# A change to a kernel

A Trainium2 kernel in raw Bass. Each change is traced through the code before it is run; then its result is given, and at the end why.

## The inputs

From the reference program:

~~~python
kernel_name = 'mk_xattn_ffn_d1_seqx_r8_363d4e'
~~~

The reference program's inputs, by name, type and shape:

~~~text
x: float32 [8, 128, 128]
ctx_1024: float32 [8, 128, 128]
L0_xattn_Wq: float32 [128, 128]
L0_xattn_bq: float32 [128]
L0_xattn_Wk: float32 [128, 128]
L0_xattn_bk: float32 [128]
L0_xattn_Wv: float32 [128, 128]
L0_xattn_bv: float32 [128]
L0_xattn_Wo: float32 [128, 128]
L0_xattn_bo: float32 [128]
L0_ffn_wq: float32 [128, 128]
L0_ffn_wk: float32 [128, 128]
L0_ffn_wv: float32 [128, 128]
L0_ffn_wo: float32 [128, 128]
L0_ffn_w1: float32 [128, 512]
L0_ffn_w2: float32 [512, 128]
L0_ffn_w3: float32 [128, 512]
L0_ffn_attn_norm_w: float32 [128]
L0_ffn_ff_norm_w: float32 [128]
L0_ffn_moe_norm_w: float32 [128]
L0_ffn_router_w: float32 [128, 8]
L0_ffn_ew1: float32 [8, 128, 128]
L0_ffn_ew2: float32 [8, 128, 128]
L0_ffn_ew3: float32 [8, 128, 128]
~~~

## The kernel

This version passes the check below. Parts that the changes do not touch are left out, as marked.

~~~python
from contextlib import ExitStack
import concourse.bass as bass
from concourse import mybir
F32 = mybir.dt.float32
F32R = mybir.dt.float32r
BF16 = mybir.dt.bfloat16
ALU = mybir.AluOpType
ACT = mybir.ActivationFunctionType
AX_X = mybir.AxisListType.X
P = 128
D = 128
H = 16
DK = D // H
# ... lines 14 to 17 left out
SCALE = 1.0 / float(DK) ** 0.5
MASKED = -1e30
# ... lines 20 to 25 stand in the diff
ROWS = ("bo", "attn_w", "ff_w", "moe_w")
def build(nc, x, ctxT, proj_a, proj_b, proj_c, row_vectors, gate, up_w_in, down, out):
    B = x.shape[0]
    NI = 2 * B
    NP = B // 2
    NC = B // 4
    NJ = FF // P + NE
    ND = FF // P
    with ExitStack() as ctx:
        def sb(name, shape, dt=F32):
            return ctx.enter_context(nc.sbuf_tensor(name, shape, dt))
        def pb(name, shape, dt=F32):
            return ctx.enter_context(nc.psum_tensor(name, shape, dt))
        def sem(name):
            return ctx.enter_context(nc.semaphore(name))
# ... lines 41 to 48 left out
        inT = sb("inT", [P, 2, 2 * P])
        xn2T_hi = sb("xn2T_hi", [P, B * P], F32R)
# ... lines 51 to 70 stand in the diff
        junk = sb("junk", [P, D])
        stats = sb("stats", [P, 2, B, 6])
# ... lines 73 to 77 left out
        rr = sb("rr", [P, 3, B])
        half_neg = sb("half_neg", [P, B])
# ... lines 80 to 87 stand in the diff
        pb_sb = sb("pb_sb", list(proj_b.shape))
        pc_sb = sb("pc_sb", list(proj_c.shape))
        wq, wk = pa_sb[:, 0:D], pa_sb[:, D:2 * D]
        bq_sb, bk_sb = pa_sb[:, 2 * D:2 * D + 1], pa_sb[:, 2 * D + 1:2 * D + 2]
# ... lines 92 to 98 left out
        rows = {name: rows_sb[:, n, :] for n, name in enumerate(ROWS)}
        gate_w = sb("gate_w", [P, NJ * P])
        up_w = sb("up_w", [P, NJ * P])
# ... lines 102 to 105 left out
        down_w = sb("down_w", [P, NJ, D])
# ... lines 107 to 110 left out
        before = sb("before", [P, NE, NE])
        gates = sb("gates", [P, NC, NE, 4])
        sil = sb("sil", [P, 2, 4 * P])
        g_buf = sb("g_buf", [P, 3, 4 * P])
# ... lines 115 to 121 stand in the diff
        gates_dram = nc.dram_tensor("gates_dram", (NC, 4 * NE, P), F32, kind="Internal").ap()
        s_ps = pb("s_ps", [P, 8 * P])
        t_ps = pb("t_ps", [P, 8 * P])
# ... lines 125 to 128 left out
        hu_ps = [s_ps, t_ps]
# ... lines 130 to 133 left out
        ld_pa = sem("ld_pa")
        ld_pb = sem("ld_pb")
        ld_pc = sem("ld_pc")
        ld_rows = sem("ld_rows")
        ld_up = sem("ld_up")
# ... lines 139 to 150 stand in the diff
        pool_chain = sem("pool_chain")
        dve_chain = sem("dve_chain")
# ... lines 153 to 156 left out
        ln2_stats = sem("ln2_stats")
        ln2_rstd = sem("ln2_rstd")
# ... lines 159 to 169 stand in the diff
        max_done = sem("max_done")
# ... lines 171 to 174 left out
        neg_in = [sem("neg_in0"), sem("neg_in1")]
        sk_ready = sem("sk_ready")
        exp_done = sem("exp_done")
        masked = sem("masked")
        pv_done = sem("pv_done")
        o_out = sem("o_out")
        l_in = [sem("l_in0"), sem("l_in1")]
        rec_done = sem("rec_done")
        on_done = sem("on_done")
# ... lines 184 to 186 left out
        ss_a = sem("ss_a")
# ... lines 188 to 215 left out
        y2_ready = sem("y2_ready")
# ... lines 217 to 222 left out
        def pair_of(i):
            return (i % B) // 2, slice(P * (i % 2), P * (i % 2 + 1))
        SLOTS = NI + GAP + 8
        def item_at(slot):
            if 0 <= slot < B:
                return slot
            return slot - GAP if B + GAP <= slot < NI + GAP else None
        def cross_at(slot):
            i = item_at(slot)
            return i if i is not None and i < B else None
        def self_at(slot):
            i = item_at(slot)
            return i if i is not None and i >= B else None
# ... lines 236 to 246 stand in the diff
            for place in range(2):
                for kind, table in (("x", X_OF), ("kq", KQ_OF), ("v", V_OF)):
                    if (n, place) in table:
                        ROUNDS.append((kind, table[n, place]))
        rank = {which: n for n, which in enumerate(ROUNDS)}
        def x_bank(f):
            return x_ps if f == 1 else f_ps
        def k_bank(f):
            return (o_ps, m_ps)[f][:, 0:2 * P] if f < 2 else f_ps[:, 0:2 * P]
        def q_bank(f):
            return (t_ps[:, 0:2 * P], o_ps[:, 2 * P:4 * P])[f] if f < 2 else f_ps[:, 2 * P:4 * P]
        def max_bank(u):
            return t_ps if u in (1, 3) else s_ps
        def max_bank_read(u):
            return (u - 1 if u < 4 else 3 if u == 4 else u)
# ... lines 262 to 268 stand in the diff
                 NI + GAP + 4: (6, 7), NI + GAP + 5: (8, 9), NI + GAP + 6: (10, 11), NI + GAP + 7: (12, 13)}
# ... lines 270 to 275 stand in the diff
        block = ctx.enter_context(nc.Block())
        @block.sync
        def _(sp):
            x_v = x.rearrange("b s d -> s b d")
            for n, (lo, hi) in enumerate(((0, 2), (2, 4), (4, B))):
                sp.dma_start(x_sb[:, lo:hi, :], x_v[:, lo:hi, :]).then_inc(ld_x[n], 16)
                sp.dma_start(ctxT_sb[:, P * lo:P * hi], ctxT[:, P * lo:P * hi]).then_inc(ld_ctx[n], 16)
            sp.dma_start(rows_sb[:, :, :].rearrange("p r d -> p (r d)"),
# ... lines 284 to 316 stand in the diff
            def gates_in(c):
                sp.wait_ge(gT_out, 16 * (c + 1))
                if c:
                    sp.wait_ge(pv_done, 2 * NI)
                for e in range(0, NE, 4):
# ... lines 322 to 332 stand in the diff
                for t in range(2):
                    sp.wait_ge(y_ready, 4 * c + 2 * t + 2)
                    b = 4 * c + 2 * t
                    sp.dma_start(out.rearrange("b s d -> s b d")[:, b:b + 2, :], y_out[:, b:b + 2, :])\
                        .then_inc(stored, 16)
            sp.wait_ge(stored, 16 * 2 * NC)
        @block.gpsimd
        def _(pool):
# ... lines 341 to 345 left out
            pool.memset(ones_bf[:, :], 1.0).then_inc(consts, 1)
            pool.memset(ident[:, :], 0.0).then_inc(c_zero, 1)
            pool.memset(half_neg[:, :], -0.5).then_inc(c_zero, 1)
# ... lines 349 to 355 stand in the diff
            def rstd1(p):
                pool.wait_ge(ln_stats, 2 * (p + 1))
                t = slice(2 * p, 2 * p + 2)
                link(pool.tensor_scalar(ve[:, 0, t], mv[:, 0, t, 1], 1.0, EPS, ALU.mult, ALU.add))
                pool.tensor_tensor(rstd[:, 0, t], ve[:, 0, t], half_neg[:, t], ALU.pow).then_inc(ln_rstd, 1)
            def split_x(f):
                pool.wait_ge(xT_sb, f + 1)
                c, src = pair_cols(f - NP), inT[:, f % 2, :]
                link(pool.tensor_scalar(xn2T_hi[:, c], src, 1.0, 0.0, ALU.mult, ALU.add))
# ... lines 365 to 372 left out
            def split_weights(j):
                c = cols(j)
                if j == 0:
                    pool.wait_ge(ld_up, 32)
# ... lines 377 to 380 left out
            def rstd2(b):
# ... lines 382 to 384 left out
            def rms(kind, t):
                link(pool.tensor_scalar(ms[:, kind, t], ss[:, kind, t], 1.0 / D, EPS, ALU.mult, ALU.add))
                return pool.tensor_tensor(rr[:, kind, t], ms[:, kind, t], half_neg[:, t], ALU.pow)
            def mask_probs(i, half):
                pool.wait_ge(exp_done, 2 * i + half + 1)
                h = 8 * (1 - half)
# ... lines 391 to 393 left out
            def normalise(i):
# ... lines 395 to 401 stand in the diff
                                   ALU.subtract, ALU.mult).then_inc(ln2_ready, 1)
            def ln1_apply(p):
                pool.wait_ge(ln_rstd, p + 1)
                for b in (2 * p, 2 * p + 1):
                    pool.tensor_scalar(xn[:, b, :], x_sb[:, b, :], mv[:, 0, b, 0:1], rstd[:, 0, b:b + 1],
                                       ALU.subtract, ALU.mult).then_inc(ln1_ready, 1)
            def set_ones(half):
                pool.wait_ge(v_zero, half + 1)
# ... lines 410 to 419 stand in the diff
                link(pool.memset(before[:, :, :], 1.0))
                pool.affine_select(out=before[:, :, :], in_=before[:, :, :], compare_op=ALU.is_gt, fill=0.0,
                                   base=0, pattern=[[1, NE], [-1, NE]], channel_multiplier=0).then_inc(consts, 1)
            def clear_v():
                pool.memset(v_aug[:, B // 2:, :, :], 0.0).then_inc(v_zero, 1)
            def add_bo(p):
# ... lines 426 to 428 left out
                for b in (2 * p, 2 * p + 1):
                    pool.tensor_tensor(x_sb[:, b, :], x_sb[:, b, :], bo2[:, :], ALU.add).then_inc(xbo_ready, 1)
            def rstd_a(i):
                pool.wait_ge(ss_a, i - B + 1)
                rms(0, slice(i - B, i - B + 1)).then_inc(rr_a, 1)
            def add_x2(i):
# ... lines 435 to 442 stand in the diff
                ln1_apply(p)
            clear_v()
# ... lines 445 to 456 stand in the diff
                    split_weights(j)
                at(split_h, H_OF.get((n - 1, 1)))
                at(split_h, H_OF.get((n, 0)))
# ... lines 460 to 465 left out
        @block.scalar
# ... lines 467 to 502 stand in the diff
                if f == 0:
# ... lines 504 to 506 left out
                n = P + NE if f >= NP else P
                src = f_ps[:, 0:2 * n].rearrange("p (t c) -> p t c", t=2)
                if f >= NP:
                    act.wait_ge(pv_done, 2 * (b + 2))
# ... lines 511 to 517 stand in the diff
                act.wait_ge(h_full, p + 1)
                if p >= 2:
                    act.wait_ge(hsplit, p - 1)
                act.copy(hT[:, p % 2, :], o_ps[:, 0:2 * P]).then_inc(hT_sb, 1)
            def evac_round(n, place):
                at(evac_x, X_OF.get((n, place)))
                at(evac_kq, KQ_OF.get((n, place)))
                at(evac_v, V_OF.get((n, place)))
                at(evac_h, H_OF.get((n, place)))
            def exps(i, half):
                act.wait_ge(sk_ready, 2 * i + half + 1)
                if i >= 2:
                    act.wait_ge(pv_done, 2 * (i - 2) + half + 1)
# ... lines 531 to 533 left out
            def take_maxrow(i):
                act.wait_ge(maxT_ready, i + 1)
                if i >= 2:
                    act.wait_ge(neg_in[i % 2], 16 * (i // 2))
                act.copy(maxrow[:, i % 2, :], x_ps[0:2 * H, 0:P]).then_inc(maxrow_ready, 1)
            def evac_o(i):
                act.wait_ge(pv_done, 2 * (i + 1))
                if i >= 2:
                    act.wait_ge(on_done, i - 1)
                act.copy(o_sb[:, i % 2, :], o_ps[:, 0:2 * P]).then_inc(o_out, 1)
            def attn_out(i):
                b = i - B
                act.wait_ge(wo_ready, i + 1)
# ... lines 547 to 556 stand in the diff
                               rt[:, 2 + c].rearrange("p t e -> p (t e)"), ACT.Exp).then_inc(rt_exp, 1)
            def take_gateT(c):
                act.wait_ge(gT_full, c + 1)
                act.copy(gateT[:, c, :], f_ps[0:4 * NE, 0:P]).then_inc(gT_sb, 1)
# ... lines 561 to 565 left out
            def square(kind, src, done, c, t):
                if 4 * c + t:
                    act.wait_ge(done, 4 * c + t)
                act.activation(junk[:, :], src[:, t, :], ACT.Square,
# ... lines 570 to 576 stand in the diff
                for t in range(4):
                    square(2, moe, ss_m, c, t)
            def dense_squares(c):
# ... lines 580 to 582 left out
                act.copy(f_sb[:, :, :].rearrange("p t d -> p (t d)"), d_ps[:, :]).then_inc(dense_sb, 1)
# ... lines 584 to 587 left out
            def ff_block(J):
                c, n = divmod(J, NJ)
                silu(J)
                if n == NE + 2:
# ... lines 592 to 615 stand in the diff
                ff_block(J)
            dense_squares(NC - 1)
        @block.tensor
        def _(pe):
            def round_x(f):
                src, ready = (xn, ln1_ready) if f < NP else (xn2, ln2_ready)
                pe.wait_ge(ready, 2 * (f % NP) + 2)
                if f >= 2:
                    pe.wait_ge(*front_read("x", f))
                for t in range(2):
                    mm = pe.transpose(x_bank(f)[:, cols(t)], src[:, 2 * (f % NP) + t, :], ident[:, :])
                mm.then_inc(f_full, 1)
            def round_k(f):
                if f == 0:
                    pe.wait_ge(ld_pa, 16)
                if f < NP:
                    pe.wait_ge(ld_ctx[min(f, 2)], 16)
                if f == NP:
                    pe.wait_ge(ld_pc, 16)
                if f >= 2:
                    pe.wait_ge(*front_read("kq", f))
                    pe.wait_ge(xT_sb, f + 1)
                mm = pe.matmul(k_bank(f), wk if f < NP else fwk,
                               ctxT_sb[:, pair_cols(f)] if f < NP else inT[:, f % 2, :], start=True, stop=True)
                if f < 2:
                    mm.then_inc(k_full, 1)
# ... lines 642 to 648 stand in the diff
                round_q(f)
            def round_v(f):
                if f == 0:
                    pe.wait_ge(ld_pb, 16)
                if f >= NP:
                    pe.wait_ge(xT_sb, f + 1)
                pe.wait_ge(*front_read("v", f))
                n = P + NE if f >= NP else P
                for t in range(2):
                    src = ctxT_sb[:, cols(2 * f + t)] if f < NP else inT[:, f % 2, cols(t)]
                    mm = pe.matmul(f_ps[:, n * t:n * (t + 1)], src, wv if f < NP else fwv_router,
                                   start=True, stop=True)
                mm.then_inc(f_full, 1)
            def round_h(p):
                pe.wait_ge(h_ready, 2 * p + 2)
                pe.wait_ge(*((hT_sb, p) if p else (o_out, NI)))
                for t in range(2):
                    mm = pe.transpose(o_ps[:, cols(t)], hh[:, 2 * p + t, :], ident[:, :])
                mm.then_inc(h_full, 1)
            def front_round(n, place):
                at(round_x, X_OF.get((n, place)))
                at(round_kq, KQ_OF.get((n, place)))
                at(round_v, V_OF.get((n, place)))
# ... lines 672 to 678 stand in the diff
            def rows32(g):
                return slice(32 * g, 32 * (g + 1))
            def scores_for_max(i, half):
# ... lines 682 to 692 stand in the diff
                if i == B:
                    pe.wait_ge(consts, 4)
                if causal:
                    for n in range(2):
                        pe.matmul(s_out[:, 4 * P * n:4 * P * (n + 1)].rearrange("p (r k) -> p r k", r=R),
# ... lines 698 to 708 stand in the diff
                if i == 0:
                    pe.wait_ge(consts, 3)
                if i:
                    pe.wait_ge(maxrow_ready, i)
                pe.matmul(x_ps[0:2 * H, 0:P], neg_parts[:, i % 2].rearrange("p g t r -> p (g t r)"), ident_bf[:, :],
                          start=True, stop=True).then_inc(maxT_ready, 1)
# ... lines 715 to 738 stand in the diff
                if half == 0:
                    pe.wait_ge(v_ready, i // 2 + 1)
                    if i >= 1:
                        pe.wait_ge(o_out, i)
                if i >= B:
                    pe.wait_ge(masked, 2 * (i - B) + half + 1)
                else:
                    pe.wait_ge(exp_done, 2 * i + half + 1)
                for a in range(2):
                    for n in range(4):
                        h = 8 * u + 4 * a + n
                        mm = pe.matmul(o_ps[32 * n:32 * (n + 1), cols(u)], v_aug[:, b, h, :], probs[:, i % 2, cols(h)],
                                       start=(a == 0), stop=(a == 1))
                mm.then_inc(pv_done, 1)
            def project_o(i):
                pe.wait_ge(on_done, i + 1)
# ... lines 755 to 759 left out
                for u in range(2):
                    mm = pe.matmul(m_ps[:, 0:P], on[:, i % 2, cols(u)], w[:, u, :], start=(u == 0), stop=(u == 1))
                mm.then_inc(wo_ready, 1)
            def up(J):
# ... lines 764 to 773 left out
                hi, lo = (hT_hi, hT_lo) if j < ND else (xn2T_hi, xn2T_lo)
                t = slice(4 * P * c, 4 * P * (c + 1))
                for n, (w_hi, w_lo) in enumerate(((gate_hi, gate_lo), (up_hi, up_lo))):
# ... lines 777 to 779 left out
                    mm = pe.matmul(o, w_lo[:, cols(j)], hi[:, t], start=False, stop=True)
                mm.then_inc(up_ready, 1)
            def down_proj(J):
                c, j = BLOCKS[J]
                pe.wait_ge(g_ready, J + 1)
                if J == 0:
                    pe.wait_ge(ld_down, 16)
                if j == ND:
                    pe.wait_ge(*((gT_sb, NC) if c else (maxrow_ready, NI)))
                if j == 0:
                    pe.wait_ge(*((dense_sb, c) if c else (wo_read, NI)))
                acc, first, last = (d_ps, 0, ND - 1) if j < ND else (e_ps[c], ND, NJ - 1)
                for t in range(4):
                    mm = pe.matmul(acc[:, cols(t)], g_buf[:, J % 3, cols(t)], down_w[:, j, :],
                                   start=(j == first and t == 0), stop=(j == last), skip_group_check=True)
                mm.then_inc(down_ready, 1)
            def gates_transpose(c):
                pe.wait_ge(gates_ready, c + 1)
                pe.wait_ge(*((gT_sb, c) if c else (v_ready, 2 * NP)))
                pe.transpose(f_ps[0:4 * NE, 0:P], gates[:, c].rearrange("p e t -> p (e t)"),
                             ident[:, :]).then_inc(gT_full, 1)
# ... lines 801 to 804 left out
            def keep_busy(n):
                for _ in range(n):
                    pe.matmul(f_ps[:, :].rearrange("p (r k) -> p r k", r=R), ones_bf[:, :],
# ... lines 808 to 826 stand in the diff
            scores_for_max(1, 1)
            front_round(1, 1)
            bias_row()
            for n in range(2, SLOTS):
                at(scores_for_max, item_at(n), 0)
# ... lines 832 to 845 stand in the diff
            down_proj(NC * NJ - 2)
            down_proj(NC * NJ - 1)
        @block.vector
        def _(dve):
# ... lines 850 to 859 left out
            def ln1_apply(p):
                dve.wait_ge(ln_rstd, p + 1)
# ... lines 862 to 874 stand in the diff
                                bv_cols.rearrange("p (u a) -> p u a", a=1).broadcast_to([P, 2, P])).then_inc(bv_set, 1)
            def add_bias_row():
                dve.wait_ge(bo_ps, 1)
                dve.wait_ge(ld_rows, 16)
                dve.tensor_tensor(bo2[:, :], m_ps[:, 0:P], rows["bo"][:, :], ALU.add).then_inc(bo_set, 1)
            def maxima(i, half):
                u = 2 * i + half
                dve.wait_ge(sq_ready, u + 1)
# ... lines 883 to 885 left out
            def split_max(i):
# ... lines 887 to 891 left out
                dve.wait_ge(neg_hi, i + 1)
# ... lines 893 to 899 stand in the diff
            def residual(b):
                dve.wait_ge(wo_ready, b + 1)
                dve.wait_ge(xbo_ready, b + 1)
                dve.tensor_tensor(x2[:, b, :], m_ps[:, 0:P], x_sb[:, b, :], ALU.add).then_inc(wo_read, 1)
            def ln2_stats_of(b):
# ... lines 905 to 909 left out
                dve.tensor_scalar(ve[:, 1, b:b + 1], mv[:, 1, b, 1:2], EPS, None, ALU.add).then_inc(ln2_stats, 1)
# ... lines 911 to 914 left out
            def attn_norm(i):
# ... lines 916 to 918 left out
                dve.scalar_tensor_tensor(out=hh[:, b, :], in0=awn[:, i % 2, :], scalar=rr[:, 0, b:b + 1],
                                         in1=xn2[:, b, :], op0=ALU.mult, op1=ALU.add).then_inc(h_ready, 1)
            def route_shift(c):
                lg = logits[:, 4 * c:4 * c + 4, :]
                dve.wait_ge(v_ready, NP + 2 * c + 2)
# ... lines 924 to 974 left out
            def add_moe(c):
                if c == 0:
                    dve.wait_ge(xh_ready, B)
                for t in range(4):
                    b = 4 * c + t
                    dve.wait_ge(y2_ready, c + 1)
                    dve.wait_ge(rr_m, 2 * c + t // 2 + 1)
                    dve.scalar_tensor_tensor(out=xh[:, b, :], in0=y2[:, t, :], scalar=rr[:, 2, b:b + 1],
                                             in1=xh[:, b, :], op0=ALU.mult, op1=ALU.add).then_inc(y1_ready, 1)
            def finish(c):
                dve.wait_ge(rr_f, c + 1)
                for t in range(4):
# ... lines 987 to 989 left out
                    dve.scalar_tensor_tensor(out=y_out[:, b, :], in0=y1[:, t, :], scalar=rr[:, 1, b:b + 1],
                                             in1=xh[:, b, :], op0=ALU.mult, op1=ALU.add).then_inc(y_ready, 1)
# ... lines 992 to 1001 left out
                    finish(c - 1)
# ... lines 1003 to 1022 stand in the diff
                    ln1_stats(3)
                at(maxima, item_at(n), 1)
                at(split_max, item_at(n))
# ... lines 1026 to 1029 left out
                at(route_shift, {NI + GAP - 5: 0, NI + GAP - 2: 1}.get(n))
# ... lines 1031 to 1039 left out
def kernel(**inputs):
# ... lines 1041 to 1045 left out
    a = {name: _np.asarray(v) for name, v in inputs.items()}
    xa = {n: a["L0_xattn_" + n] for n in ("Wq", "bq", "Wk", "bk", "Wv", "bv", "Wo", "bo")}
    fa = {n[len("L0_ffn_"):]: v for n, v in a.items() if n.startswith("L0_ffn_")}
    def blocks(w):
        return w.reshape(-1, EH, D).transpose(1, 0, 2).reshape(EH, -1)
    def beside(w):
        return w.transpose(1, 0, 2).reshape(D, -1)
    def cols_of_rows(w):
# ... lines 1054 to 1060 stand in the diff
        "in_x": a["x"],
        "in_ctxT": a["ctx_1024"].transpose(2, 0, 1).reshape(D, -1),
# ... lines 1063 to 1079 left out
~~~

## The check

Each version is built for the chip and then run in the instruction-level simulator with its race detector on. The run must end, and the outputs must be finite and agree with the reference within bounds. A version can fail by a data race, a semaphore race, a deadlock, NaN or inf, wrong values, a read of memory that it has not written, or a refusal by the build. The simulator fills memory that was never written with NaN and refuses most reads of bytes that still belong to an earlier tile. The race detector takes semaphore waits and drains, with what follows from them, as order. Queue order serves between TensorE's matmuls and transposes, except in the row-tile case below; on another engine it does not order a compute instruction's write after an earlier compute instruction's read, whatever the distance. It also counts as data races, when nothing orders them, two engines on one PSUM bank and 32-partition quadrant, reads included; two matmuls from different row tiles of one tiling mode into one bank and quadrant; and two Pool instructions in which different Q7 cores both read or both write the same 16 partitions, the cores being counted from each operand's start partition. A wait on an engine's compute instruction covers its earlier compute instructions. Most reads of SBUF or PSUM bytes last written under another tensor's name are refused, padding included.

## Change 1, to the kernel above

~~~diff
--- before.py
+++ after.py
@@ -20,6 +20,7 @@
 R = 4
 G = H // R
 GAP = 1
+NT = 3
 PROJ_A = ("wqT", "wkT", "bq", "bk")
 PROJ_B = ("wvT", "wo", "bv")
 PROJ_C = ("fwq", "fwk", "fwv", "router", "fwo")
@@ -51,20 +52,18 @@
         xn2T_lo = sb("xn2T_lo", [P, B * P], F32R)
         hT_hi = sb("hT_hi", [P, B * P], F32R)
         hT_lo = sb("hT_lo", [P, B * P], F32R)
-        q_sb = sb("q_sb", [P, NP, 2 * P])
-        k_sb = sb("k_sb", [P, NP, 2 * P])
-        qm = sb("qm", [P, 2, R, 2 * P])
-        km = sb("km", [P, NP, R, 2 * P])
-        v_aug = sb("v_aug", [P, B, H, 32])
+        parts = sb("parts", [P, 2, 4, 2 * P], F32R)
+        terms = sb("terms", [P, NT, R, 2, 2 * P], F32R)
+        v_flat = sb("v_flat", [P, (B * H + 8) * 32])
+        v_aug = v_flat[:, 0:B * H * 32].rearrange("p (b h c) -> p b h c", b=B, h=H)
         negmax = sb("negmax", [P, 2, H])
         neg_parts = sb("neg_parts", [P, 2, G, 2, R], BF16)
-        maxrow = sb("maxrow", [2 * H, 2, P], BF16)
-        negrow = sb("negrow", [P, 2, R, P], BF16)
+        maxrow = sb("maxrow", [2 * H, 2, P], F32R)
         ones_bf = sb("ones_bf", [P, P], BF16)
         probs = sb("probs", [P, 2, H * P])
         o_sb = sb("o_sb", [P, 2, 2 * P])
-        l_sb = sb("l_sb", [P, 2, 2 * P])
-        rl = sb("rl", [P, 2, 2 * P])
+        l_sb = sb("l_sb", [P, 2, P])
+        rl = sb("rl", [P, 2, P])
         on = sb("on", [P, 2, 2 * P])
         aw = sb("aw", [P, 2, D])
         awn = sb("awn", [P, 2, D])
@@ -80,8 +79,6 @@
         ident = sb("ident", [P, P])
         ident_bf = sb("ident_bf", [P, P], BF16)
         causal_bf = sb("causal_bf", [P, P], BF16)
-        mask4 = sb("mask4", [P, R])
-        bk4 = sb("bk4", [P, R])
         bv_wide = sb("bv_wide", [P, 2, P])
         bo2 = sb("bo2", [P, D])
         pa_sb = sb("pa_sb", list(proj_a.shape))
@@ -115,7 +112,7 @@
         gateT = sb("gateT", [4 * NE, NC, P])
         gate_rows = [sb("gate_rows", [P, NE, 4 * P])[:, :, :],
                      probs[:, :, :].rearrange("p b (e n) -> p (b e) n", n=4 * P)]
-        late = km[:, :, :, :].rearrange("p a r n -> p (a r n)")
+        late = v_flat[:, 0:B * H * 16]
         moe, f_sb, y1, y2 = (late[:, n * 4 * D:(n + 1) * 4 * D].rearrange("p (t d) -> p t d", t=4)
                              for n in range(4))
         y_out = x_sb
@@ -139,12 +136,8 @@
         ld_down = sem("ld_down")
         consts = sem("consts")
         c_zero = sem("c_zero")
-        mask_set = sem("mask_set")
         v_zero = sem("v_zero")
         v_set = sem("v_set")
-        l_set = sem("l_set")
-        row_set = sem("row_set")
-        qm_zero = sem("qm_zero")
         bv_set = sem("bv_set")
         bo_ps = sem("bo_ps")
         bo_set = sem("bo_set")
@@ -159,11 +152,13 @@
         ln2_ready = sem("ln2_ready")
         f_full = sem("f_full")
         xT_sb = sem("xT_sb")
-        k_ready = sem("k_ready")
-        q_ready = sem("q_ready")
-        km_ready = sem("km_ready")
         k_full = sem("k_full")
-        qm_in = [sem("qm_in0"), sem("qm_in1")]
+        terms_set = sem("terms_set")
+        k_hi = sem("k_hi")
+        q_hi = sem("q_hi")
+        k_lo = sem("k_lo")
+        q_lo = sem("q_lo")
+        terms_in = [sem("terms_in0"), sem("terms_in1")]
         v_ready = sem("v_ready")
         xsplit = sem("xsplit")
         sq_ready = sem("sq_ready")
@@ -236,11 +231,11 @@
         def at(stage, which, *args):
             if which is not None:
                 stage(which, *args)
-        X_OF = {(2, 0): 2, (3, 0): 3} | {(2 * p + 7, 1): NP + p for p in range(NP)}
-        KQ_OF = {(2, 1): 2, (3, 1): 3} | {(2 * p + 8, 0): NP + p for p in range(NP)}
-        V_OF = {(1, 0): 0, (1, 1): 1, (4, 0): 2, (5, 0): 3} | {(2 * p + 8, 1): NP + p for p in range(NP)}
+        X_OF = {(2, 0): 2, (3, 0): 3} | {(2 * p + 7, 0): NP + p for p in range(NP)}
+        KQ_OF = {(2, 1): 2, (3, 1): 3} | {(2 * p + 7, 1): NP + p for p in range(NP)}
+        V_OF = {(1, 0): 0, (1, 1): 1, (4, 0): 2, (5, 0): 3} | {(2 * p + 8, 0): NP + p for p in range(NP)}
         H_OF = {(NI + GAP + 3, 0): 0, (NI + GAP + 3, 1): 1, (NI + GAP + 5, 0): 2, (NI + GAP + 7, 0): 3}
-        QM_OF = {2 * f: f for f in range(2 * NP)}
+        SPLIT_AT = {n + 1: f for (n, _), f in KQ_OF.items()}
         GATE_T = {NI + GAP - 2: 0, NI + GAP + 2: 1}
         ROUNDS = [("x", 0), ("kq", 0), ("x", 1), ("kq", 1)]
         for n in range(SLOTS):
@@ -262,7 +257,7 @@
         def front_read(kind, f):
             n = rank[kind, f]
             before_it, m = ROUNDS[0 if n == 4 else n - 1]
-            return {"x": xT_sb, "kq": k_ready, "v": v_ready}[before_it], m + 1
+            return {"x": xT_sb, "kq": q_lo, "v": v_ready}[before_it], m + 1
         BLOCKS = [(c, j) for c in range(NC) for j in (*range(ND, NJ), *range(ND))]
         FIRST_DENSE = NE
         EARLY = {NI + GAP: (0,), NI + GAP + 1: (1,), NI + GAP + 2: (2, 3), NI + GAP + 3: (4, 5),
@@ -270,6 +265,8 @@
         EARLY_ACT = EARLY | {NI + GAP: (), NI + GAP + 1: (0, 1)}
         N_EARLY = sum(len(v) for v in EARLY.values())
         WEIGHTS = {3: (0,), 4: (1, 2), 5: (3, 4), 6: (5, 6), 7: (7,), 8: (8,), 9: (9,), 10: (10,), 11: (11,)}
+        def terms_full(f):
+            return terms_in[f % 2], 16 * sum(4 if e < NT else 5 for e in range(f % 2, f + 1, 2))
         def up_taken(J):
             c, n = divmod(J, NJ)
             return (up_read, NE * c + n + 1) if n < NE else (g_ready, J + 1)
@@ -284,33 +281,38 @@
                          bass.AP(tensor=row_vectors.tensor, offset=row_vectors.offset,
                                  ap=[[0, P], [1, len(ROWS) * D]])).then_inc(ld_rows, 16)
             sp.dma_start(pc_sb[:, :], proj_c).then_inc(ld_pc, 16)
-            def load_weights(n):
-                dst, src, done = ((gate_w[:, :], gate, ld_up), (up_w[:, :], up_w_in, ld_up),
-                                  (down_w[:, :, :].rearrange("p j d -> p (j d)"), down, ld_down))[n]
-                sp.dma_start(dst, src).then_inc(done, 16)
-            def mask_q(f):
-                p = f % NP
-                sp.wait_ge(q_ready, f + 1)
-                if f >= 2:
-                    sp.wait_ge(sk_ready, 4 * (f - 1))
+            def take_terms(f, t, which, *parts_of):
+                into = terms[t:t + 125:4, f % NT]
+                into = into if which == (0, 1) else into[:, :, which[0], :]
+                lo, hi = parts_of
+                sp.dma_start(into, parts[:, f % 2, lo:hi, :]).then_inc(terms_in[f % 2], 16)
+            def terms_high(f):
+                if f < NT:
+                    sp.wait_ge(terms_set, 2 * (f + 1))
                 else:
-                    sp.wait_ge(qm_zero, 1)
-                for r in range(R):
-                    sp.dma_start(qm[r:r + 125:4, f % 2, r, :], q_sb[r:r + 125:4, p, :]).then_inc(qm_in[f % 2], 16)
+                    sp.wait_ge(sk_ready, 4 * (f - NT + 1))
+                    sp.dma_start(terms[3:116:16, f % NT, :, 0, :], terms[7:120:16, f % NT, :, 0, :])\
+                        .then_inc(terms_in[f % 2], 16)
+                sp.wait_ge(k_hi, f + 1)
+                take_terms(f, 0, (1,), 1, 2)
+                sp.wait_ge(q_hi, f + 1)
+                take_terms(f, 0, (0,), 2, 3)
+            def terms_low(f):
+                sp.wait_ge(k_lo, f + 1)
+                if f:
+                    take_terms(f, 2, (0, 1), 2, 4)
+                sp.wait_ge(q_lo, f + 1)
+                take_terms(f, 1, (0, 1), 0, 2)
             def max_rows(i):
                 sp.wait_ge(maxrow_ready, i + 1)
-                if i >= 2:
-                    sp.wait_ge(sk_ready, 2 * (i - 1))
-                else:
-                    sp.wait_ge(row_set, 1)
-                sp.dma_start(negrow[0:113:16, i % 2], maxrow[:, i % 2, :]).then_inc(neg_in[i % 2], 16)
+                _, c = pair_of(i)
+                sp.dma_start(terms[3:116:16, i // 2 % NT, :, 0, c], maxrow[:, i % 2, :]).then_inc(neg_in[i % 2], 16)
             def sum_rows(i):
                 sp.wait_ge(o_out, i + 1)
                 if i >= 2:
                     sp.wait_ge(rec_done, i - 1)
-                else:
-                    sp.wait_ge(l_set, 1)
-                sp.dma_start(l_sb[0:127:2, i % 2, :], o_sb[1:128:2, i % 2, :]).then_inc(l_in[i % 2], 16)
+                sp.dma_start(l_sb[0:127:2, i % 2, :], o_sb[1:128:2, i % 2, 0:P]).then_inc(l_in[i % 2], 16)
+                sp.dma_start(l_sb[1:128:2, i % 2, :], o_sb[0:127:2, i % 2, P:2 * P]).then_inc(l_in[i % 2], 16)
             def gates_out(c):
                 sp.wait_ge(gT_sb, c + 1)
                 sp.dma_start(gates_dram[c], gateT[:, c, :]).then_inc(gT_out, 16)
@@ -322,11 +324,14 @@
                     src = bass.AP(tensor=gates_dram.tensor, offset=gates_dram.offset + 4 * (NE * c + e) * P,
                                   ap=[[0, P], [1, 16 * P]])
                     sp.dma_start(gate_rows[c][:, e:e + 4, :].rearrange("p e n -> p (e n)"), src).then_inc(gate_in[c], 16)
+            for f in range(2):
+                terms_high(f)
+                terms_low(f)
             for n in range(SLOTS):
-                at(sum_rows, item_at(n - 4))
-                at(load_weights, {0: 0, 1: 1, 2: 2}.get(n))
+                at(terms_high, SPLIT_AT.get(n))
                 at(max_rows, item_at(n - 1))
-                at(mask_q, QM_OF.get(n))
+                at(terms_low, SPLIT_AT.get(n))
+                at(sum_rows, item_at(n - 3))
                 at(gates_out, GATE_T.get(n))
                 at(gates_in, GATE_T.get(n - 1))
             for c in range(NC):
@@ -349,7 +354,10 @@
             pool.wait_ge(c_zero, 2)
             pool.affine_select(out=ident[:, :], in_=ident[:, :], compare_op=ALU.not_equal, fill=1.0, base=0,
                                pattern=[[-1, P]], channel_multiplier=1).then_inc(consts, 1)
-            pool.memset(qm[:, :, :, :], 0.0).then_inc(qm_zero, 1)
+            def clear_terms(f):
+                for n in range(2):
+                    pool.memset(terms[:, f, :, n, :].bitcast(F32), float(n)).then_inc(terms_set, 1)
+            clear_terms(0)
             link(pool.memset(ident_bf[:, :], 0.0))
             pool.affine_select(out=ident_bf[:, :], in_=ident_bf[:, :], compare_op=ALU.not_equal, fill=1.0,
                                base=0, pattern=[[-1, P]], channel_multiplier=1).then_inc(consts, 1)
@@ -395,7 +403,10 @@
                 pool.wait_ge(rec_done, i + 1)
                 if i >= 2:
                     pool.wait_ge(wo_ready, i - 1)
-                pool.tensor_tensor(on[:, i % 2, :], o_sb[:, i % 2, :], rl[:, i % 2, :], ALU.mult).then_inc(on_done, 1)
+                pool.tensor_tensor(on[:, i % 2, :].rearrange("p (u q) -> p u q", u=2),
+                                   o_sb[:, i % 2, :].rearrange("p (u q) -> p u q", u=2),
+                                   rl[:, i % 2, :].rearrange("p (u q) -> p u q", u=1).broadcast_to([P, 2, P]),
+                                   ALU.mult).then_inc(on_done, 1)
             def apply2(b):
                 pool.wait_ge(ln2_rstd, b + 1)
                 pool.tensor_scalar(xn2[:, b, :], x2[:, b, :], mv[:, 1, b, 0:1], rstd[:, 1, b:b + 1],
@@ -410,10 +421,10 @@
                 for a in range(2):
                     for u in range(2):
                         h = 8 * u + 4 * a
-                        pool.memset(v_aug[:, B // 2 * half:B // 2 * (half + 1), h:h + 4, 16 * a + 1:16 * a + 16:2], 1.0)\
+                        c = 16 * a + 1 - u
+                        pool.memset(v_aug[:, B // 2 * half:B // 2 * (half + 1), h:h + 4, c:c + 15:2], 1.0)\
                             .then_inc(v_set, 1)
             def more_constants():
-                pool.memset(negrow[:, :, :, :], 0.0).then_inc(row_set, 1)
                 link(pool.memset(causal_bf[:, :], 0.0))
                 pool.affine_select(out=causal_bf[:, :], in_=causal_bf[:, :], compare_op=ALU.is_ge, fill=MASKED,
                                    base=0, pattern=[[-1, P]], channel_multiplier=1).then_inc(consts, 1)
@@ -435,8 +446,10 @@
                 pool.wait_ge(h_ready, i - B + 1)
                 pool.tensor_tensor(xh[:, i - B, :], x2[:, i - B, :], hh[:, i - B, :], ALU.add).then_inc(xh_ready, 1)
             rstd1(0)
+            clear_terms(1)
+            rstd1(1)
             more_constants()
-            rstd1(1)
+            clear_terms(2)
             set_ones(0)
             for p in range(2, NP):
                 rstd1(p)
@@ -445,12 +458,12 @@
             set_ones(1)
             for n in range(SLOTS):
                 at(mask_probs, self_at(n - 3), 1)
-                at(rstd2, cross_at(n - 6))
-                at(apply2, cross_at(n - 6))
+                at(rstd_a, self_at(n - 6))
                 at(mask_probs, self_at(n - 2), 0)
-                at(normalise, item_at(n - 5))
-                at(rstd_a, self_at(n - 6))
-                at(split_x, X_OF.get((n - 1, 1)) if n > 4 else None)
+                at(normalise, item_at(n - 4))
+                at(rstd2, cross_at(n - 5))
+                at(apply2, cross_at(n - 5))
+                at(split_x, X_OF.get((n - 1, 0)) if n > 4 else None)
                 at(add_bo, n - 2 if 2 <= n < NP + 2 else None)
                 at(add_x2, self_at(n - 7))
                 for j in WEIGHTS.get(n, ()):
@@ -467,36 +480,30 @@
         def _(act):
             act.dma_start(pa_sb[:, :], proj_a).then_inc(ld_pa, 16)
             act.dma_start(pb_sb[:, :], proj_b).then_inc(ld_pb, 16)
+            def load_weights(n):
+                dst, src, done = ((gate_w[:, :], gate, ld_up), (up_w[:, :], up_w_in, ld_up),
+                                  (down_w[:, :, :].rearrange("p j d -> p (j d)"), down, ld_down))[n]
+                act.dma_start(dst, src).then_inc(done, 16)
             def evac_x(f):
                 act.wait_ge(f_full, rank["x", f] + 1)
                 if f >= NP + 2:
                     act.wait_ge(xsplit, f - NP - 1)
                 act.copy(inT[:, f % 2, :], x_bank(f)[:, 0:2 * P]).then_inc(xT_sb, 1)
-            def evac_km(f):
-                p = f % NP
-                if f == 0:
-                    act.wait_ge(mask_set, 2)
-                if f >= NP:
-                    act.wait_ge(sk_ready, 4 * (p + 1))
-                for r in range(R):
-                    if f < NP:
-                        act.activation(km[:, p, r, :], k_bank(f), ACT.Identity, bias=bk4[:, r:r + 1],
-                                       scale=mask4[:, r:r + 1]).then_inc(km_ready, 1)
-                    else:
-                        act.activation(km[:, p, r, :], k_bank(f), ACT.Copy, scale=mask4[:, r:r + 1])\
-                            .then_inc(km_ready, 1)
-            def evac_q_and_k(f):
-                p = f % NP
+            def high_of(src, part, bias, f, done):
+                if f >= 2:
+                    act.wait_ge(*terms_full(f - 2))
                 if f < NP:
-                    act.activation(q_sb[:, p, :], q_bank(f), ACT.Identity, bias=bq_sb).then_inc(q_ready, 1)
-                    act.activation(k_sb[:, p, :], k_bank(f), ACT.Identity, bias=bk_sb).then_inc(k_ready, 1)
+                    act.activation(parts[:, f % 2, part, :], src, ACT.Identity, bias=bias).then_inc(done, 1)
                 else:
-                    act.copy(q_sb[:, p, :], q_bank(f)).then_inc(q_ready, 1)
-                    act.copy(k_sb[:, p, :], k_bank(f)).then_inc(k_ready, 1)
+                    act.copy(parts[:, f % 2, part, :], src).then_inc(done, 1)
+            def evac_k(f):
+                high_of(k_bank(f), 1, bk_sb, f, k_hi)
+            def evac_q(f):
+                high_of(q_bank(f), 2, bq_sb, f, q_hi)
             def evac_kq(f):
                 act.wait_ge(f_full, rank["kq", f] + 1)
-                evac_km(f)
-                evac_q_and_k(f)
+                evac_k(f)
+                evac_q(f)
             def evac_v(f):
                 act.wait_ge(f_full, rank["v", f] + 1)
                 b = 2 * (f % NP)
@@ -511,7 +518,9 @@
                     act.copy(logits[:, b:b + 2, :], src[:, :, P:])
                 for t in range(2):
                     for a in range(2):
-                        dst = v_aug[:, b + t, :, 16 * a:16 * a + 16:2].rearrange("p (u a n) d -> p a u n d", u=2, a=2)[:, a]
+                        at_u = ((b + t) * H + 4 * a) * 32 + 16 * a
+                        dst = v_flat[:, at_u:at_u + 2 * (8 * 32 + 1)].rearrange("p (u c) -> p u c", u=2)[:, :, 0:4 * 32]\
+                            .rearrange("p u (n c) -> p u n c", n=4)[:, :, :, 0:16:2]
                         ins = act.copy(dst, src[:, t, 0:P].rearrange("p (u a n d) -> p a u n d", u=2, a=2, n=4)[:, a])
                 ins.then_inc(v_ready, 1)
             def evac_h(p):
@@ -547,10 +556,13 @@
                 if b >= 2:
                     act.wait_ge(awn_done, b - 1)
                 act.copy(aw[:, i % 2, :], m_ps[:, 0:P]).then_inc(wo_read, 1)
+            def attn_square(i):
+                b = i - B
                 act.wait_ge(wo_read, i + 1)
+                if b:
+                    act.wait_ge(ss_a, b)
                 act.activation(junk[:, :], aw[:, i % 2, :], ACT.Square, accum_out=ss[:, 0, b:b + 1])\
                     .then_inc(ss_a, 1)
-                act.wait_ge(ss_a, b + 1)
             def route_exp(c):
                 act.wait_ge(rt_shift, c + 1)
                 act.activation(rt[:, 4 + c].rearrange("p t e -> p (t e)"),
@@ -570,7 +582,7 @@
                                accum_out=ss[:, kind, 4 * c + t:4 * c + t + 1]).then_inc(done, 1)
             def moe_squares(c):
                 act.wait_ge(down_ready, NJ * c + NE)
-                act.wait_ge(*((y2_ready, c) if c else (sq_ready, 2 * NI)))
+                act.wait_ge(*((y2_ready, c) if c else (pv_done, 2 * (B + B // 2))))
                 act.copy(moe[:, :, :].rearrange("p t d -> p (t d)"), e_ps[c][:, :]).then_inc(moe_sb, 1)
                 act.wait_ge(moe_sb, c + 1)
                 act.wait_ge(*((ss_f, 4 * c) if c else (ss_a, B)))
@@ -592,24 +604,30 @@
                     moe_squares(c)
                 if c and n == 2:
                     dense_squares(c - 1)
-            evac_x(0)
             for f in range(2):
                 act.wait_ge(k_full, f + 1)
-                evac_km(f)
-                if f:
-                    evac_x(f)
+                evac_k(f)
+            for f in range(2):
+                evac_x(f)
                 act.wait_ge(f_full, rank["kq", f] + 1)
-                evac_q_and_k(f)
+                evac_q(f)
+                if f == 0:
+                    act.wait_ge(terms_set, 2)
+                    act.wait_ge(q_hi, 1)
+                    act.wait_ge(k_lo, 1)
+                    act.dma_start(terms[2:127:4, 0], parts[:, 0, 2:4, :]).then_inc(terms_in[0], 16)
             for n in range(SLOTS):
-                at(evac_o, item_at(n - 4))
                 evac_round(n - 1, 1)
                 at(exps, item_at(n - 2), 0)
+                at(load_weights, {0: 0, 1: 1, 2: 2}.get(n))
                 at(take_maxrow, item_at(n - 1))
                 at(take_gateT, GATE_T.get(n))
-                at(attn_out, self_at(n - 6))
+                at(attn_out, self_at(n - 5))
+                evac_round(n, 0)
+                at(evac_o, item_at(n - 3))
                 at(route_exp, {NI + GAP - 4: 0, NI + GAP - 1: 1}.get(n))
-                evac_round(n, 0)
                 at(exps, item_at(n - 2), 1)
+                at(attn_square, self_at(n - 5))
                 for J in EARLY_ACT.get(n, ()):
                     ff_block(J)
             for J in range(N_EARLY, NC * NJ):
@@ -642,7 +660,7 @@
             def round_q(f):
                 pe.wait_ge(xT_sb, f + 1)
                 if f == 1:
-                    pe.wait_ge(k_ready, 1)
+                    pe.wait_ge(k_lo, 1)
                 pe.matmul(q_bank(f), wq if f < NP else fwq, inT[:, f % 2, :], start=True, stop=True).then_inc(f_full, 1)
             def round_kq(f):
                 round_k(f)
@@ -672,7 +690,7 @@
                 at(round_h, H_OF.get((n, place)))
             def bias_row():
                 pe.wait_ge(bv_set, 1)
-                pe.wait_ge(k_ready, 2)
+                pe.wait_ge(k_lo, 2)
                 for u in range(2):
                     mm = pe.matmul(m_ps[:, 0:P], bv_wide[:, u, :], wo[:, u, :], start=(u == 0), stop=(u == 1))
                 mm.then_inc(bo_ps, 1)
@@ -682,11 +700,8 @@
                 u = 2 * i + half
                 p, c = pair_of(i)
                 if half == 0 and i % 2 == 0:
-                    pe.wait_ge(q_ready, i // 2 + 1)
-                    pe.wait_ge(km_ready, R * (i // 2 + 1))
-                if u == 1:
-                    pe.wait_ge(q_ready, 1)
-                elif u:
+                    pe.wait_ge(*terms_full(i // 2))
+                if u >= 2:
                     pe.wait_ge(max_done, max_bank_read(u))
                 s_out = max_bank(u)
                 causal = i >= B
@@ -698,11 +713,12 @@
                                   ident_bf[:, :],
                                   causal_bf[:, :].rearrange("p (a k) -> p a k", a=1).broadcast_to([P, R, P]),
                                   start=True, stop=False, skip_group_check=True)
-                for n in range(2):
-                    g = 2 * half + n
-                    mm = pe.matmul(s_out[:, 4 * P * n:4 * P * (n + 1)].rearrange("p (r k) -> p r k", r=R),
-                                   q_sb[rows32(g), p, c], km[rows32(g), p, :, c],
-                                   start=not causal, stop=True, skip_group_check=causal)
+                for r in range(R):
+                    for n in range(2):
+                        of = terms[rows32(2 * half + n), i // 2 % NT, r]
+                        at_c = P * (R * n + r)
+                        mm = pe.matmul(s_out[:, at_c:at_c + P], of[:, 0, c], of[:, 1, c],
+                                       start=not causal, stop=True, skip_group_check=causal)
                 mm.then_inc(sq_ready, 1)
             def max_transpose(i):
                 pe.wait_ge(neg_split, i + 1)
@@ -715,24 +731,17 @@
             def scores_for_exp(i, half):
                 u = 2 * i + half
                 p, c = pair_of(i)
-                if half == 0 and i % 2 == 0:
-                    pe.wait_ge(k_ready, i // 2 + 1)
-                    pe.wait_ge(qm_in[(i // 2) % 2], 64 * (i // 4 + 1))
                 if u:
                     pe.wait_ge(exp_done, u)
                 else:
                     pe.wait_ge(max_done, 4)
-                for n in range(2):
-                    g = 2 * (1 - half) + n
-                    pe.matmul(t_ps[:, 4 * P * n:4 * P * (n + 1)].rearrange("p (r q) -> p r q", r=R),
-                              k_sb[rows32(g), p, c], qm[rows32(g), (i // 2) % 2, :, c], start=True, stop=False)
                 if half == 0:
                     pe.wait_ge(neg_in[i % 2], 16 * (i // 2 + 1))
-                for n in range(2):
-                    g = 2 * (1 - half) + n
-                    mm = pe.matmul(t_ps[:, 4 * P * n:4 * P * (n + 1)], ones_bf[32 * g:32 * g + 17, :],
-                                   negrow[32 * g:32 * g + 17, i % 2].rearrange("p r q -> p (r q)"),
-                                   start=False, stop=True)
+                for r in range(R):
+                    for n in range(2):
+                        of = terms[rows32(2 * (1 - half) + n), i // 2 % NT, r]
+                        at_c = P * (R * n + r)
+                        mm = pe.matmul(t_ps[:, at_c:at_c + P], of[:, 1, c], of[:, 0, c], start=True, stop=True)
                 mm.then_inc(sk_ready, 1)
             def probs_v(i, half):
                 b, u = i % B, 1 - half
@@ -808,19 +817,21 @@
                               ones_bf[:, :].rearrange("p (a k) -> p a k", a=1).broadcast_to([P, R, P]),
                               start=True, stop=True)
             pe.wait_ge(consts, 1)
-            keep_busy(14)
+            keep_busy(8)
+            round_k(0)
+            keep_busy(2)
+            round_k(1)
+            keep_busy(2)
             pe.wait_ge(consts, 2)
             round_x(0)
-            round_k(0)
             round_q(0)
-            keep_busy(4)
-            scores_for_max(0, 0)
-            round_k(1)
-            scores_for_max(0, 1)
-            keep_busy(5)
+            keep_busy(2)
             round_x(1)
             round_q(1)
-            keep_busy(2)
+            keep_busy(6)
+            scores_for_max(0, 0)
+            scores_for_max(0, 1)
+            keep_busy(3)
             scores_for_max(1, 0)
             max_transpose(0)
             front_round(1, 0)
@@ -832,14 +843,14 @@
                 at(scores_for_exp, item_at(n - 2), 0)
                 at(max_transpose, item_at(n - 1))
                 at(probs_v, item_at(n - 3), 0)
+                at(project_o, item_at(n - 5))
+                at(probs_v, item_at(n - 3), 1)
                 front_round(n, 0)
                 at(scores_for_max, item_at(n), 1)
                 at(scores_for_exp, item_at(n - 2), 1)
-                at(probs_v, item_at(n - 3), 1)
                 at(gates_transpose, GATE_T.get(n))
                 for J in EARLY.get(n, ()):
                     ff_block(J)
-                at(project_o, item_at(n - 5))
                 front_round(n, 1)
             for J in range(N_EARLY, NC * NJ):
                 ff_block(J)
@@ -862,13 +873,18 @@
                 for b in (2 * p, 2 * p + 1):
                     dve.tensor_scalar(xn[:, b, :], x_sb[:, b, :], mv[:, 0, b, 0:1], rstd[:, 0, b:b + 1],
                                       ALU.subtract, ALU.mult).then_inc(ln1_ready, 1)
-            def set_mask():
-                dve.wait_ge(consts, 2)
-                dve.tensor_reduce(mask4[:, :], ident[:, :].rearrange("p (j r) -> p r j", r=R), AX_X, ALU.add)\
-                    .then_inc(mask_set, 1)
-                dve.wait_ge(ld_pa, 16)
-                dve.wait_ge(mask_set, 1)
-                dve.tensor_scalar(bk4[:, :], mask4[:, :], bk_sb, None, ALU.mult).then_inc(mask_set, 1)
+            def low_of(src, low, high, bias, f, hi_done, done):
+                dve.wait_ge(hi_done, f + 1)
+                part = parts[:, f % 2, high, :].bitcast(F32)
+                if f < NP:
+                    dve.scalar_tensor_tensor(out=parts[:, f % 2, low, :], in0=src, scalar=bias, in1=part,
+                                             op0=ALU.add, op1=ALU.subtract).then_inc(done, 1)
+                else:
+                    dve.tensor_tensor(parts[:, f % 2, low, :], src, part, ALU.subtract).then_inc(done, 1)
+            def split_k(f):
+                low_of(k_bank(f), 3, 1, bk_sb, f, k_hi, k_lo)
+            def split_q(f):
+                low_of(q_bank(f), 0, 2, bq_sb, f, q_hi, q_lo)
             def spread_bv():
                 dve.wait_ge(ld_pb, 16)
                 dve.tensor_copy(bv_wide[:, :, :],
@@ -893,7 +909,7 @@
                 dve.tensor_tensor(neg_parts[:, i % 2, :, 1, :], whole, neg_parts[:, i % 2, :, 0, :],
                                   ALU.subtract).then_inc(neg_split, 1)
             def reciprocal(i):
-                dve.wait_ge(l_in[i % 2], 16 * (i // 2 + 1))
+                dve.wait_ge(l_in[i % 2], 32 * (i // 2 + 1))
                 if i >= 2:
                     dve.wait_ge(on_done, i - 1)
                 dve.reciprocal(rl[:, i % 2, :], l_sb[:, i % 2, :]).then_inc(rec_done, 1)
@@ -1003,20 +1019,24 @@
             def clear_v():
                 dve.memset(v_aug[:, 0:B // 2, :, :], 0.0).then_inc(v_zero, 1)
             clear_v()
-            dve.memset(l_sb[:, :, :], 1.0).then_inc(l_set, 1)
             ln1_stats(0)
-            set_mask()
+            dve.wait_ge(ld_pa, 16)
+            split_k(0)
             ln1_apply(0)
             ln1_stats(1)
+            split_k(1)
+            split_q(0)
+            ln1_apply(1)
+            split_q(1)
             for n in range(SLOTS):
                 at(attn_norm, self_at(n - 7))
-                at(residual, cross_at(n - 6))
-                at(ln2_stats_of, cross_at(n - 6))
                 at(maxima, item_at(n), 0)
-                at(reciprocal, item_at(n - 5))
+                at(split_k, SPLIT_AT.get(n))
+                at(split_q, SPLIT_AT.get(n))
+                at(reciprocal, item_at(n - 4))
                 at(attn_scale, self_at(n - 6))
-                if n == 0:
-                    ln1_apply(1)
+                at(residual, cross_at(n - 5))
+                at(ln2_stats_of, cross_at(n - 5))
                 if n == 1:
                     ln1_stats(2)
                 if n == 2:
@@ -1054,7 +1074,9 @@
         return w.reshape(-1, 4, 4, DK).transpose(0, 1, 3, 2).reshape(-1, D)
     def rows_of_heads(w):
         out = _np.zeros((4, 2 * DK, 2, 2, w.shape[1]), w.dtype)
-        out[:, :, 0] = w.reshape(2, 2, 4, DK, -1).transpose(2, 1, 3, 0, 4).reshape(4, 2 * DK, 2, -1)
+        rows = w.reshape(2, 2, 4, DK, -1).transpose(2, 1, 3, 0, 4).reshape(4, 2 * DK, 2, -1)
+        for u in range(2):
+            out[:, :, u, u] = rows[:, :, u]
         return out.reshape(P, -1)
     side = lambda *parts: _np.concatenate(parts, axis=1)
     arrays = {
~~~

### Trace

1. Hunks in order.
 - Constants: `NT = 3` added.
 - Buffers: `q_sb`, `k_sb`, `qm`, `km` and `negrow` go. `parts` and `terms` (F32R) come. `v_aug` becomes a view of `v_flat`. `l_sb` and `rl` halve; `mask4` and `bk4` go.
 - `late` moves from `km` onto `v_flat`.
 - Semaphores: `k_ready`, `q_ready`, `km_ready`, `qm_in`, `l_set`, `row_set`, `mask_set`, `qm_zero` go; `terms_set`, `k_hi`, `q_hi`, `k_lo`, `q_lo`, `terms_in` come.
 - Tables: X/KQ/V rounds shift; `SPLIT_AT` is added; `front_read` uses `q_lo`.
 - SP: `terms_high`, `terms_low`, a new `max_rows`, two DMAs in `sum_rows`.
 - Pool: `clear_terms`, a broadcast `normalise`, new ones columns, moved slots.
 - ACT: `high_of` evacuates k and q once each; weight loads move here; `attn_square` is separated.
 - PE: scores use 32-row `terms` slices; the order changes.
 - DVE: `low_of` reads the k and q PSUM banks a second time; `set_mask` goes.
 - Host: `rows_of_heads` is block-placed.

2. Shapes of the term DMAs. `terms[t:t+125:4, slot]` is 32 rows by [4, 2, 256]; `parts[:, f % 2, lo:hi, :]` is 128 rows by [2, 256]. Source partition 4m+r meets destination (m, r) in the same element order, 65536 elements on both sides. The earlier `negrow[0:113:16]` from `maxrow` was flattened the same way, 8 by [4, 128] against 32 by [128]. Counts agree.

3. Rows of `terms`: residues 0, 1 and 2 mod 4 carry hi·hi, lo and cross terms; residue 3 holds 0.0 at n=0 and 1.0 at n=1 from `clear_terms`. `max_rows` writes rows 3, 19, ..., 115 (8 rows by 4 by 128 = 32 by 128). The reset source, rows 7, 23, ..., 119, is never written by a maximum, so it stays zero. All residues are written before PE reads: `pe.wait_ge(*terms_full(i // 2))`.

4. Does `terms_full` count right? For f=0: k high 16, q high 16, ACT's own low DMA 16, the t=1 DMA 16, so 64. For f=2, 128. For f=3 there are 4 + 5 DMAs, 144, including the reset. Can the reset for f=3 enter the count of f=1 early? It waits `sk_ready` 4, that is `scores_for_exp(1, 1)` in PE slot 3. PE passed `terms_full(1)` at `scores_for_max(2, 0)` in slot 2, earlier on PE. The same distance holds for f=4 and later. The count is sound.

5. Is there a cycle at the start? ACT `evac_k(0)` raises `k_hi`; DVE `split_k(0)` waits it and raises `k_lo`; PE `round_q(1)` waits `k_lo` 1; ACT waits `k_lo` 1 only for its low DMA. DVE has nothing waiting on that DMA before it. Each wait is fed by an earlier position, so this part runs.

6. Slot reuse of `parts`: `act.wait_ge(*terms_full(f - 2))` precedes each high write. DVE's low writes follow `k_hi` and `q_hi` of the same f, which ACT raises after that wait. Closed.

7. PSUM for the first two pairs. `k_bank(0)` is `o_ps[:, 0:256]`, `k_bank(1)` is `m_ps[:, 0:256]`, `q_bank(0)` is `t_ps`, `q_bank(1)` is `o_ps[:, 256:512]`. DVE's `split_k(0)` on `o_ps` ends before `round_q(1)`, through `k_lo` 1, and so before ACT reads that bank for q(1). In `m_ps`, DVE follows ACT through `k_hi`, and `bias_row` waits `k_lo` 2. No two engines meet.

8. PSUM for f >= 2. `k_bank(f)` is `f_ps[:, 0:2 * P]` and `q_bank(f)` is `f_ps[:, 2 * P:4 * P]`. Are they one bank? `keep_busy` writes all of `f_ps[:, :]`, viewed with r=4, from a [P, 4, 128] operand: 512 fp32, 2 KiB, in one matmul. The Trainium skill's PSUM page limits one matmul to one 2 KiB bank, so k and q of f >= 2 share a bank on all four quadrants.

9. Who reads it, under which waits? On ACT:
 `evac_k(f)` reads columns 0:256, `.then_inc(k_hi, 1)`, and `evac_q(f)` follows at once, reading 256:512. The only wait between them is `terms_full(f - 2)`, already met by `evac_k`.
 On DVE: `split_k(f)` does `dve.wait_ge(hi_done, f + 1)` on `k_hi` and reads `f_ps[:, 0:256]`.
 So for f=2, `k_hi` reaching 3 releases DVE exactly as ACT starts `evac_q(2)`. The columns are disjoint, but the bank and quadrants are the same.

10. Could another chain order them? Take f=2: round at slot 2 place 1, ACT evacuates in slot 3 through `evac_round(n - 1, 1)`, DVE splits in slot 3 by `SPLIT_AT[3] = 2`.
 DVE after ACT: before `split_k(2)`, slot 3 has `maxima(3, 0)`, waiting `sq_ready` 7. PE's `scores_for_max(3, 0)` waits `max_done` 6; item 3 is odd, so it waits no `terms_full`. PE's slot-2 rounds wait `v_ready` 2 and `xT_sb` 3 of earlier rounds, and `xT_sb` 3 precedes `evac_kq(2)` on ACT. Nothing there needs `q_hi` 3. `split_q` does wait `q_hi`, but it stands after `split_k`.
 ACT after DVE: `evac_q(2)` would need a wait on `k_lo` 3. `high_of` contains none; ACT's only printed `k_lo` wait is the initial one for value 1.
 Neither direction is ordered.

11. Middle and last trips: f=4 is split at slot 8 and f=7 at slot 14, by the same two functions, with `act.copy` and `tensor_tensor` instead. The bank is again `f_ps`, and the missing wait is the same. The earlier version read both halves on ACT alone, so the second reader is new.

12. Does `front_read` help? The next round waits `q_lo`, which covers DVE's earlier `split_k` and, through `q_hi`, ACT's reads. That protects PE's overwrite of `f_ps`, not the ACT and DVE reads against each other.

13. Other places, briefly. `l_sb`: rows 0, 2, ... come from u=0 and rows 1, 3, ... from u=1, two DMAs per item, and `32 * (i // 2 + 1)` matches. All 128 rows are written, so dropping the memset leaves no unwritten read. `v_flat` has 8·32 extra columns for the u-strided view in `evac_v`: its largest end is (127·16 + ...)-style head offsets inside the last batch plus 514, and only a slice 0:128 of each half is touched. `late` needs 2048 columns of the B·H·16 with B=8; the `moe` write waits `pv_done` 24, that is items 0 to 11, after batches 0 to 3 have been used for the last time. That agrees with the half covered.

14. Weighing: the reads in steps 8 to 10 are two engines on one bank and quadrant without order, reads included in the check. The pattern arises on every pair from f=2, with DVE released by the increment right before ACT's second read. No refusal or deadlock turned up in the printed lines before it. The forecast is a data race, a PSUM bank conflict between ACT `evac_q(2)` and DVE `split_k(2)` on `f_ps`.

Verdict before the run: it fails with a data race (chance of passing: 10 in 100).

### Result

The version was refused by the build.

~~~text
ValueError: only gpsimd can initiate dmas that cast (dtypes that differ, or float32r to float32r), but attempted to cast in_=AP(tensor=SBTensorHandle(name='parts', shape=VecI64([128, 2, 4, 256]), dtype=dt.float32r, base_partition=0, manual_sbuf_range=None, manual_base_name=None, donated_from=None), offset=256, ap=[[2048, 128], [256, 1], [1, 256]], const_val=None, runtime_checks=(), dep_tracking_offset=None) to out=AP(tensor=SBTensorHandle(name='terms', shape=VecI64([128, 3, 4, 2, 256]), dtype=dt.float32r, base_partition=0, manual_sbuf_range=None, manual_base_name=None, donated_from=None), offset=256, ap=[[24576, 32], [512, 4], [1, 256]], const_val=None, runtime_checks=(), dep_tracking_offset=None)
  line 274, in build: @block.sync
  line 328, in _: terms_high(f)
  line 297, in terms_high: take_terms(f, 0, (1,), 1, 2)
  line 288, in take_terms: sp.dma_start(into, parts[:, f % 2, lo:hi, :]).then_inc(terms_in[f % 2], 16)
~~~

## Trying a fix

The message refuses `terms_high(0)`'s first DMA: source `parts` at offset 256 (part 1, k high) and destination `terms` at offset 256 (n = 1) are both float32r, which counts as a cast that only gpsimd may issue. Change 1 declared `parts`, `terms` and `maxrow` as F32R. The same slip stands in `take_terms`, the `terms` reset, `max_rows` and ACT's low DMA. These copies need the same 4-byte elements moved unconverted, so both sides need an F32 view; the compute operands keep F32R. Steps 8 to 10 name a second fault: for f >= 2, `split_k` is released by `k_hi` while `evac_q` reads the other half of bank `f_ps`. It must wait `q_hi`; f < 2 keeps `k_hi`, whose banks are separate and whose `k_lo` feeds `round_q(1)`.

~~~diff
--- before.py
+++ after.py
@@ -286,5 +286,5 @@
                 into = into if which == (0, 1) else into[:, :, which[0], :]
                 lo, hi = parts_of
-                sp.dma_start(into, parts[:, f % 2, lo:hi, :]).then_inc(terms_in[f % 2], 16)
+                sp.dma_start(into.bitcast(F32), parts[:, f % 2, lo:hi, :].bitcast(F32)).then_inc(terms_in[f % 2], 16)
             def terms_high(f):
                 if f < NT:
@@ -292,5 +292,6 @@
                 else:
                     sp.wait_ge(sk_ready, 4 * (f - NT + 1))
-                    sp.dma_start(terms[3:116:16, f % NT, :, 0, :], terms[7:120:16, f % NT, :, 0, :])\
+                    sp.dma_start(terms[3:116:16, f % NT, :, 0, :].bitcast(F32),
+                                 terms[7:120:16, f % NT, :, 0, :].bitcast(F32))\
                         .then_inc(terms_in[f % 2], 16)
                 sp.wait_ge(k_hi, f + 1)
@@ -307,5 +308,6 @@
                 sp.wait_ge(maxrow_ready, i + 1)
                 _, c = pair_of(i)
-                sp.dma_start(terms[3:116:16, i // 2 % NT, :, 0, c], maxrow[:, i % 2, :]).then_inc(neg_in[i % 2], 16)
+                sp.dma_start(terms[3:116:16, i // 2 % NT, :, 0, c].bitcast(F32),
+                             maxrow[:, i % 2, :].bitcast(F32)).then_inc(neg_in[i % 2], 16)
             def sum_rows(i):
                 sp.wait_ge(o_out, i + 1)
@@ -616,5 +618,6 @@
                     act.wait_ge(q_hi, 1)
                     act.wait_ge(k_lo, 1)
-                    act.dma_start(terms[2:127:4, 0], parts[:, 0, 2:4, :]).then_inc(terms_in[0], 16)
+                    act.dma_start(terms[2:127:4, 0].bitcast(F32), parts[:, 0, 2:4, :].bitcast(F32))\
+                        .then_inc(terms_in[0], 16)
             for n in range(SLOTS):
                 evac_round(n - 1, 1)
@@ -883,5 +886,5 @@
                     dve.tensor_tensor(parts[:, f % 2, low, :], src, part, ALU.subtract).then_inc(done, 1)
             def split_k(f):
-                low_of(k_bank(f), 3, 1, bk_sb, f, k_hi, k_lo)
+                low_of(k_bank(f), 3, 1, bk_sb, f, k_hi if f < 2 else q_hi, k_lo)
             def split_q(f):
                 low_of(q_bank(f), 0, 2, bq_sb, f, q_hi, q_lo)
~~~

All four kinds of DMA over the F32R buffers now have F32 on both sides, with shapes, bytes and semaphore counts unchanged. For f >= 2, `q_hi` f + 1 covers both ACT reads before DVE enters `f_ps`. ACT needs only the terms of f - 2 before it raises that count, so the later wait closes no cycle. The remaining risk is another fault hidden by the refusal, such as an unordered reuse or a rule for float32r matmuls on 32 rows; a pass is somewhat likelier than not. Chance of passing: 66 in 100.

The patched version passed the check.

The pass confirms a version with the F32 views and the `q_hi` wait together; neither was tested alone, and it was not run on a chip. The patch cures the refusal, and gives up DVE's read of k beside ACT's read of q for f >= 2. "It must wait `q_hi`" is too strong: `evac_q` waiting for `k_lo` would also order the reads. "ACT needs only the terms of f - 2" is false: `evac_kq` also waits `f_full`.

## Why change 1 failed

The rule that decides the case stands in the message and in the Trainium skill on DMA: a float32r source is read as float32, so a float32r destination always casts, and a cast during DMA is for GpSimd alone. Before the change `maxrow` and `negrow` were both BF16, and `q_sb` and `qm` both F32, so those SP copies cast nothing. For the second fault, the check counts two engines' unordered accesses to one PSUM bank and quadrant as a race, reads included; before, ACT alone read both halves.

On a chip. The build refuses this version, so no program exists and nothing reaches a chip.

The trace in hindsight. Step 2 went wrong: "Counts agree" checked partitions and elements of the term DMAs but never dtype against issuing engine. Its precedent, the `negrow` copy, was BF16 on both sides and says nothing of float32r. So step 14's "No refusal or deadlock turned up" rested on a check that was not made.

Step 4's "The same distance holds for f=4 and later" is false at f = 6: the reset waits `sk_ready` 16, from `scores_for_exp(7, 1)` in slot 9, and PE passes `terms_full(4)` at `scores_for_max(8, 0)` in that same slot, because of `GAP`. It still stands earlier on PE, so the count is sound.

Step 2 also gives 65536 elements without distinction; the two high copies move 128·256 = 32768 each. Step 13's end of the `v_flat` view is garbled: the last start is (7·16 + 4)·32 + 16 = 3728, plus 514 makes 4242 of 4352 columns.

The bank conflict of steps 8 to 10 follows from the printed waits, but the refusal came before any run could show it.

To carry over. When a change makes tiles float32r and moves them by DMA from SP or ACT, check the dtype on both sides: dtypes that differ are a cast, and so is float32r to float32r, and only GpSimd may issue a DMA that casts. F32 views on both sides move the same bytes without one. Matching shapes do not settle it.
